# A change to a kernel

A Trainium2 kernel in raw Bass. Each change is traced through the code before it is run; then its result is given, and at the end why.

## The inputs

From the reference program:

~~~python
kernel_name = 'mk_flamingo_gated_d4_seqx_r8_b9ae39'
~~~

The reference program's inputs, by name, type and shape:

~~~text
x: float32 [8, 56, 128]
ctx_1024: float32 [8, 1500, 128]
mask_BxS2_ff1: float32 [8, 1500]
mask_BxS2_bk0: bool [8, 1500]
g_xattn: float32 [4]
g_ffn: float32 [4]
L0_xattn_wq: float32 [128, 128]
L0_xattn_wk: float32 [128, 128]
L0_xattn_wv: float32 [128, 128]
L0_xattn_ln_gamma: float32 [128]
L0_xattn_ln_beta: float32 [128]
L0_xattn_dense_w: float32 [128, 128]
L0_xattn_dense_b: float32 [128]
L0_ffn_w_gate: float32 [512, 128]
L0_ffn_w_up: float32 [512, 128]
L0_ffn_w_down: float32 [128, 512]
L1_xattn_q_w: float32 [128, 128]
L1_xattn_q_b: float32 [128]
L1_xattn_k_w: float32 [128, 128]
L1_xattn_k_b: float32 [128]
L1_xattn_v_w: float32 [128, 128]
L1_xattn_v_b: float32 [128]
L1_xattn_o_w: float32 [128, 128]
L1_xattn_o_b: float32 [128]
L1_ffn_router_w: float32 [16, 128]
L1_ffn_gate_up_w: float32 [16, 128, 256]
L1_ffn_down_w: float32 [16, 128, 128]
L1_ffn_shared_gate_w: float32 [256, 128]
L1_ffn_shared_up_w: float32 [256, 128]
L1_ffn_shared_down_w: float32 [128, 256]
L2_xattn_ln_x_w: float32 [128]
L2_xattn_ln_x_b: float32 [128]
L2_xattn_ln_l_w: float32 [128]
L2_xattn_ln_l_b: float32 [128]
L2_xattn_Wq: float32 [128, 512]
L2_xattn_Wkv: float32 [128, 1024]
L2_xattn_q_scale: float32 [64]
L2_xattn_k_scale: float32 [64]
L2_xattn_Wo: float32 [512, 128]
L2_xattn_ln_o_w: float32 [128]
L2_xattn_ln_o_b: float32 [128]
L2_ffn_w1: float32 [512, 128]
L2_ffn_b1: float32 [512]
L2_ffn_w2: float32 [128, 512]
L2_ffn_b2: float32 [128]
L2_ffn_gamma: float32 [128]
L2_ffn_beta: float32 [128]
L3_xattn_Wv: float32 [128, 128]
L3_xattn_Wk: float32 [128, 128]
L3_xattn_Wq: float32 [128, 128]
L3_xattn_Wo: float32 [128, 128]
L3_xattn_bo: float32 [128]
L3_ffn_gate_w: float32 [8, 128]
L3_ffn_gate_up_w: float32 [8, 1024, 128]
L3_ffn_down_w: float32 [8, 128, 512]
~~~

## The kernel

This version passes the check below. Parts that the changes do not touch are left out, as marked.

~~~python
from contextlib import ExitStack, contextmanager
import numpy as np
import concourse.bass as bass
from concourse import mybir
F32 = mybir.dt.float32
F16 = mybir.dt.float16
BF16 = mybir.dt.bfloat16
U8 = mybir.dt.uint8
ALU = mybir.AluOpType
ACT = mybir.ActivationFunctionType
AX = mybir.AxisListType
D = 128
B = 8
S = 56
N = B * S
NT = 4
TT = N // NT
# ... lines 18 to 24 left out
FF = 512
# ... lines 26 to 60 left out
            rot[i - half, i] = 1.0
    put("rot", rot)
    put("mean", np.ones((D, D)))
    put("hmask", f[:, None] // HD16 == np.arange(16)[None, :])
    num_a, den_a = np.zeros((D, 3, D)), np.zeros((D, 3, D))
    num_b, den_b = np.zeros((D, 2, D)), np.zeros((D, 2, D))
    for g in range(4):
        for h in range(3):
            for d in range(HD16):
                num_a[32 * g + 8 * h + d, h, (3 * g + h) * 8 + d] = 1.0
                den_a[32 * g + 24, h, (3 * g + h) * 8 + d] = 1.0
    for g in range(2):
        for h in range(2):
            for d in range(HD16):
                num_b[32 * g + 8 * h + d, h, (12 + 2 * g + h) * 8 + d] = 1.0
                den_b[32 * g + 16, h, (12 + 2 * g + h) * 8 + d] = 1.0
    put("numA", num_a)
    put("denA", den_a)
    put("numB", num_b)
    put("denB", den_b)
    put("rank", np.tile(16.0 - np.arange(16), (D, 1)))
    put("gmask", f[:, None] // 32 == np.arange(4)[None, :])
    sel = np.zeros((D, 2, 4, D), np.float16)
    for g in range(4):
        for hh in range(4):
            for d in range(HD16):
                src = (4 * g + hh) * 8 + d
                sel[src, 0, g, 32 * hh + 8 + d] = 1.0
                sel[src, 0, g, 32 * hh + 16 + d] = 1.0
                sel[src, 1, g, 32 * hh + 24 + d] = 1.0
    pad = np.zeros((2, 8, C), np.float16)
    pad[0] = 1.0
    return c, sel, pad
A_LOADS = 8
N_LOADS = 14
# ... lines 96 to 105 stand in the diff
    def __init__(self, eng, sem):
        self.eng, self.sem, self.n, self.turns = eng, sem, 0, None
    def step(self, ins):
        ins.then_inc(self.sem, 1)
        self.n += 1
    def sync(self):
        self.eng.wait_ge(self.sem, self.n if self.turns is None else self.turns + self.n)
    def link(self, ins):
        self.step(ins)
        self.sync()
    @contextmanager
    def loop(self, i, per_turn, turns):
        before = self.n
        self.turns = i * per_turn
        yield
        assert self.n - before == per_turn, self.n - before
        self.turns = None
        self.n = before + per_turn * turns
class Count:
    def __init__(self, eng, sem):
        self.eng, self.sem, self.n = eng, sem, 0
    def next(self, k=1):
        self.n += k
        self.eng.wait_ge(self.sem, self.n)
def a_uses(b):
    return 0 if isinstance(b, int) and b == 0 else 21 * b - 12
def build(nc, io, out):
    ctx = ExitStack()
    with ctx:
        def sb(name, shape, dt=F32):
            return ctx.enter_context(nc.sbuf_tensor(name, shape, dt))[tuple(slice(0, n) for n in shape)]
        def sem(name):
            return ctx.enter_context(nc.semaphore(name))
        d_cln = nc.dram_tensor("d_cln", (B, KP, KT * D), F32).ap()
        d_clnT = nc.dram_tensor("d_clnT", (B, D, 2, C), F16).ap()
# ... lines 141 to 146 left out
        ps = ctx.enter_context(nc.psum_tensor("ps", [128, 8, 512], F32))
# ... lines 148 to 225 left out
        big2 = carve([TT, NT, FF])
        big3 = carve([TT, NT, FF])
        zq = carve([TT, NT, D], BF16)
        zqT = carve([D, N], BF16)
        hq = carve([TT, NT, FF], BF16)
        hqT = carve([D, 4, N], BF16)
# ... lines 232 to 241 left out
        kvt = carve([D, B, D])
# ... lines 243 to 286 left out
        q_lo = carve([D, N], F16)
        qst3 = carve([D, B, 4, 4, S], F16)
        p3 = [carve([KP, 16, S]) for _ in range(2)]
        oA = carve([D, B, 3, S])
        oB = carve([64, B, 2, S])
        mx3 = carve([TT, 8, 3])
        m3 = carve([TT, 8])
        sm8 = carve([TT, 8, NT, 8])
        wt3 = carve([TT, NT, 8])
        at[0] = core_end
        h3 = [carve([D, 4, N]) for _ in range(2)]
        wh3 = [carve([D, 2, 2 * FF], F16) for _ in range(2)]
        xTh = carve([D, 2, N], F16)
        ld_c = [sem(f"context_loaded{i}") for i in range(2)]
        ld_a, ld_w = sem("first_weights_loaded"), sem("weights_loaded")
        a_ready, v3_ones = sem("first_weights_ready"), sem("l3_value_blocks_set")
        st = [sem(f"context_results_stored{i}") for i in range(2)]
        a_full, a_free = sem("act_banks_full"), sem("act_banks_free")
        d_full, d_free = sem("dve_banks_full"), sem("dve_banks_free")
        v3_free = sem("value_banks_free")
        wsum_in, wsum = sem("weight_sums_ready"), sem("weight_sums_summed")
        w_ready = sem("weights_ready")
        c_var, c_sd = sem("context_variance"), sem("context_deviation")
        c_hat, c_lned = sem("context_normalised"), sem("context_affine")
        l0_var, l0_sd = sem("l0_variance"), sem("l0_deviation")
        l0_kn, l0_kaff = sem("l0_keys_normalised"), sem("l0_keys_affine")
        l0_w, l0_rhs = sem("l0_value_weights"), sem("l0_rhs_ready")
        l0_kp = sem("l0_kprime_ready")
        k_hi_ready, cln_hi = sem("l3_k_hi_ready"), sem("context_hi_ready")
        qt_hi = sem("l2_queries_hi_ready")
        sq_used = sem("l2_squares_used")
        acc_full, acc_used = sem("kv_sums_full"), sem("kv_sums_used")
        rn_sq, rn_sd = sem("l2_key_squares"), sem("l2_key_norms")
        dve_s, pool_s = sem("dve_steps"), sem("pool_steps")
        pe_passed = sem("tensor_waits_passed")
        operand, product = sem("operand_ready"), sem("product_ready")
# ... lines 323 to 328 stand in the diff
        l1_kv, l1_ak = sem("l1_keys_values_products"), sem("l1_keys_values_copied")
        l1_k, l1_sr = sem("l1_keys_ready"), sem("l1_scores_read")
        l1_kq, l1_s, l1_m = sem("l1_key_blocks"), sem("l1_scores"), sem("l1_shifted")
        l1_p, l1_t, l1_pt = sem("l1_probs"), sem("l1_probs_transposed"), sem("l1_probsT_ready")
        l1_o, l1_on, l1_ot = sem("l1_out"), sem("l1_out_normalised"), sem("l1_out_transposed")
        l1_done = sem("l1_pair_done")
        ex_ld = [sem(f"expert_loaded{i}") for i in range(2)]
        ex_ldd = [sem(f"expert_down_loaded{i}") for i in range(2)]
        ex_hi, ex_split = sem("expert_weights_hi_ready"), sem("expert_weights_split")
        ex_gu, ex_act, ex_h = sem("expert_gate_up"), sem("expert_activated"), sem("expert_hidden")
        ex_dn, ex_w, ex_acc = sem("expert_down"), sem("expert_weighted"), sem("expert_added")
        ld_m = sem("layer_weights_loaded")
        st_m = sem("latents_stored")
        l2_ld = [sem(f"l2_loaded{i}") for i in range(2)]
        l2_s, l2_sc, l2_p, l2_pv = sem("l2_sim"), sem("l2_scaled"), sem("l2_probs"), sem("l2_pv_tile")
        l2_m = sem("l2_joined_matrices")
        ld_rn = sem("latent_key_norms_loaded")
        l2_zero = sem("l2_queries_zeroed")
        l2_on, l2_t, l2_done = sem("l2_out_normalised"), sem("l2_out_transposed"), sem("l2_batch_done")
        l3_ld = [[sem(f"l3_keys_loaded{i}_{u}") for u in range(3)] for i in range(2)]
        l3_ldv = [sem(f"l3_values_loaded{i}") for i in range(2)]
        l3_pad = sem("l3_pad_loaded")
        l3_q, l3_mx, l3_mxd = sem("l3_queries_ready"), sem("l3_max_sim"), sem("l3_max_done")
        l3_dg, l3_sh, l3_row = sem("l3_maxima_ready"), sem("l3_maxima_turned"), sem("l3_shift_rows_ready")
        l3_s, l3_p, l3_pv, l3_o = sem("l3_sim"), sem("l3_probs"), sem("l3_pv_tile"), sem("l3_out_copied")
        l3_done = sem("l3_attention_done")
        st_out = sem("out_stored")
        lat_ready, l3_free, out_ready = sem("latents_ready"), sem("l2_memory_free"), sem("out_ready")
        block = ctx.enter_context(nc.Block())
        def batch(t, b):
            names = "abcd"[:len(t.shape) - 2]
            return t[bass.ds(b, 1)].rearrange("o p " + " ".join(names) + " -> (o p) " + " ".join(names))
        k3_in = d_k3.rearrange("n g e (s d) c -> n s (g e) d c", s=3)
        @block.sync
        def _(sp):
            def load_context(b, p):
# ... lines 365 to 368 left out
            n_first = 4
            first = [(ident, io["cst"][:, 0:D]), (w_l0[:, 0, :], io["L0_wk"]), (w_l0[:, 1, :], io["L0_wv"]),
                     (w_k3, io["L3_wkT"]), (w_v3, io["L3_wvT"]),
                     (em, io["mask"].rearrange("b (p j) -> p b j", j=KT)), (w_k2, io["L2_wk"]),
                     (vec[:, 0:n_first, :], io["vec"][0:n_first].unsqueeze(0).broadcast_to([D, n_first, D]))]
            for dst, src in first:
                sp.dma_start(dst, src).then_inc(ld_a, 16)
            load_context(1, 1)
            rest = [(wraw, io["wquant"]), (cst[:, D:CST_N], io["cst"][:, D:CST_N]),
                    (vec[:, n_first:, :], io["vec"][n_first:].unsqueeze(0)
                     .broadcast_to([D, len(V128) - n_first, D])),
# ... lines 380 to 385 left out
            for dst, src in rest:
                sp.dma_start(dst, src).then_inc(ld_w, 16)
# ... lines 388 to 414 left out
            for dst, name in ((w_kT2, "L2_wkT"), (w_vT2, "L2_wvT"), (w_o2, "L2_wo"), (w_q2, "L2_wq"),
                              (qk_col, "qk_cols")):
                sp.dma_start(dst, io[name]).then_inc(ld_m, 16)
# ... lines 418 to 446 left out
            sp.wait_ge(ln_rstd, RSTD["latent_k"])
# ... lines 448 to 501 left out
        def _(pe):
            op = Count(pe, operand)
            def transposes(src, k):
                for t in range(NT):
                    last = pe.transpose(ps[0:D, k, TT * t:TT * t + TT], src[:, t, :], ident[0:TT, 0:TT])
                last.then_inc(product, 1)
            def by_tokens(srcT, w, k, cols=D):
# ... lines 509 to 511 left out
                mm.then_inc(product, 1)
# ... lines 513 to 532 left out
            def context(b, p, loads, first=False):
# ... lines 534 to 540 left out
                if first:
# ... lines 542 to 548 left out
                if first:
# ... lines 550 to 570 left out
                if first:
# ... lines 572 to 582 left out
            context(0, 0, 1, first=True)
# ... lines 584 to 590 left out
            for b in range(B):
                mm = pe.transpose(ps[0:D, b // 4, D * (b % 4):D * (b % 4) + D], kv_all[:, b, 0:D], ident)
            mm.then_inc(product, 1)
            op.next()
            for b in range(B):
                mm = pe.matmul(ps[0:D, 2 + b // 4, D * (b % 4):D * (b % 4) + D], kvt[:, b, :], w_l0[:, 1, :],
                               start=True, stop=True)
            mm.then_inc(product, 1)
            op.next()
            transposes(z, 4)
            pe.wait_ge(l1_ld, L1_LOADS * 16)
            for t in range(NT):
                last = pe.transpose(ps[0:D, 0, TT * t:TT * t + TT], c56[:, t, :], ident[0:TT, 0:TT])
            last.then_inc(l1_kv, 1)
            op.next()
            by_tokens(xT, w_q0[:, :], 5)
            pe.wait_ge(l1_ak, 1)
            pe.matmul(ps[0:D, 1, 0:N], w_l1[:, 1, :], c56T, start=True, stop=True).then_inc(l1_kv, 1)
            op.next()
            transposes(y2, 4)
            op.next()
            for b in range(B):
                pe.matmul(ps[0:S, 6 + b // 4, D * (b % 4):D * (b % 4) + D], xT[:, S * b:S * b + S], kvm[:, b, :],
                          start=True, stop=True)
                mm = pe.matmul(ps[0:S, 5, 16 * b:16 * b + 16], xT[:, S * b:S * b + S], ksm[:, b, :],
                               start=True, stop=True)
            mm.then_inc(product, 1)
            pe.wait_ge(l1_ak, 2)
            pe.matmul(ps[0:D, 0, 0:N], cs("rot"), k1T, start=True, stop=True).then_inc(l1_kv, 1)
            for b in range(B):
                dst = ps[0:S, 2 + b // 4, D * (b % 4):D * (b % 4) + D]
                pe.matmul(dst, c56T[:, S * b:S * b + S], w_l1[:, 2, :], start=True, stop=False)
                mm = pe.matmul(dst, cs("mean", 1)[:, 0:S], vec[0:1, V128.index("L1_vb"), :], start=False, stop=True)
            mm.then_inc(l1_kv, 1)
            pe.wait_ge(l0_ld, 16)
# ... lines 626 to 632 stand in the diff
                    mm = pe.transpose(zps[:, TT * t:TT * t + TT], zq[:, t, :], ident_h[0:TT, 0:TT])
                mm.then_inc(product, 1)
                op.next()
                for t in range(NT):
                    for m in range(n_first):
# ... lines 638 to 659 stand in the diff
            pe.matmul(ps[0:D, 1, 0:N], w_l1[:, 0, :], xT, start=True, stop=True).then_inc(product, 1)
            op.next()
            pe.matmul(ps[0:D, 2, 0:N], cs("rot"), q1T[:, 0:N], start=True, stop=True).then_inc(product, 1)
            op.next()
            def scores1(i):
                pe.wait_ge(l1_kq, i + 1)
                if i:
                    pe.wait_ge(l1_sr, i)
                for e in range(2):
                    at = (2 * i + e) * S
                    for half in range(2):
                        mm = pe.matmul(ps[64 * e:64 * e + 64, half, 0:8 * S], q1T[:, at:at + 64],
                                       kblk[i % 2][:, e, 8 * half:8 * half + 8, :].rearrange("p h s -> p (h s)"),
                                       start=True, stop=True)
                mm.then_inc(l1_s, 1)
            def turn_probs1(i):
                pe.wait_ge(l1_p, i + 1)
                for h in range(16):
                    mm = pe.transpose(ps[0:S, 2 + h // 4, D * (h % 4):D * (h % 4) + D], pr1[i % 2][:, h, :], ident)
                mm.then_inc(l1_t, 1)
            def out1(i):
                pe.wait_ge(l1_pt, i + 1)
                if i:
                    pe.wait_ge(l1_on, i)
                for e in range(2):
                    for h in range(16):
                        mm = pe.matmul(ps[64 * e:64 * e + 64, 6, 9 * h:9 * h + 9], pT1[:, h, 64 * e:64 * e + 64],
                                       v1[:, 2 * i + e, h, :], start=True, stop=True)
                mm.then_inc(l1_o, 1)
            def turn_out1(i):
                pe.wait_ge(l1_on, i + 1)
                if i:
                    pe.wait_ge(l1_done, i)
                pe.transpose(ps[0:D, 7, 0:D], o1, ident).then_inc(l1_ot, 1)
            scores1(0)
# ... lines 695 to 746 left out
            for w in (w_q2, w_k2):
                for t in range(NT):
                    mm = pe.matmul(ps[0:TT, t if w is w_q2 else 4 + t, :], xT[:, TT * t:TT * t + TT], w,
                                   start=True, stop=True)
                    if w is w_q2 or t == NT - 1:
                        mm.then_inc(product, 1)
# ... lines 753 to 757 left out
            mm.then_inc(product, 1)
            op.next()
            for h in range(H8):
                mm = pe.matmul(ps[0:D, (4 + h) % 8, 0:N], w_kT2[:, h // 2, :], qT2[:, h, :], start=True, stop=True)
                if h % 4 == 3:
                    mm.then_inc(product, 1)
# ... lines 764 to 774 left out
            def pv2(b, p, t):
                rows = KP if t < KT else S
                pe.wait_ge(l2_p, (KT + 1) * b + t + 3)
                for c in range(4):
                    dst = ps[0:TT, 4 + 2 * p, 129 * c:129 * c + 129] if c < 3 else ps[0:TT, 5 + 2 * p, 0:129]
                    mm = pe.matmul(dst, pexp[(t + p) % 2][0:rows, TT * c:TT * c + TT], cln_s[p][0:rows, t, :],
                                   start=(t == 0 and c in (0, 3)), stop=(t == KT), skip_group_check=True)
                mm.then_inc(l2_pv, 1)
            def turn2(b):
                pe.wait_ge(l2_on, b)
                pe.wait_ge(l2_done, b)
                for c in range(4):
                    mm = pe.transpose(ps[0:D, 2, TT * c:TT * c + TT], onrm[:, c, :], ident[0:TT, 0:TT])
                mm.then_inc(l2_t, 1)
            def batch2(b, p, loads, first=False, more=True):
                for t in range(KT + 1):
                    if t + 2 <= KT:
                        sim2(b, p, t + 2)
                    elif more:
                        if t + 2 == KT + 1:
                            pe.wait_ge(l2_ld[1 - p], 80 * loads)
                        sim2(b + 1, 1 - p, t + 1 - KT)
                    pv2(b, p, t)
                    if t == 4 and not first:
                        turn2(b)
            pe.wait_ge(l2_ld[0], 80)
            sim2(0, 0, 0)
            sim2(0, 0, 1)
            batch2(0, 0, 1, first=True)
            batch2(1, 1, 2)
            with pe.Fori(1, B // 2 - 1) as i:
                for p in range(2):
                    batch2(2 * i + p, p, i + 1 + p)
            batch2(B - 2, 0, B // 2)
            batch2(B - 1, 1, None, more=False)
            turn2(B)
            pe.wait_ge(l2_done, B + 1)
            for t in range(NT):
                for h in range(H8):
# ... lines 814 to 820 stand in the diff
            pe.matmul(ps[0:D, 1, 0:N], w_q3[:, :], xT, start=True, stop=True).then_inc(product, 1)
            op.next()
            for g in range(4):
                pe.matmul(ps[0:D, g, 0:N], sel[:, 0, g, :], q_hi, start=True, stop=False)
                mm = pe.matmul(ps[0:D, g, 0:N], sel[:, 1, g, :], q_lo, start=False, stop=True)
            mm.then_inc(product, 1)
            def max_sim(bn, pn, u, loads):
                third, pair = u // 8, u % 8
                if pair == 0:
                    pe.wait_ge(l3_ld[pn][third], 64 * loads)
                pe.wait_ge(l3_mxd, 24 * bn + u + 1)
                q = qst3[:, bass.ds(bn, 1), pair // 2, 2 * (pair % 2):2 * (pair % 2) + 2, :]
                pe.matmul(ps[0:TT, MAX_BANKS[u % 3], 0:500], q.rearrange("p o h q -> p (o h q)"),
                          kst[pn][:, pair // 2, 500 * third:500 * third + 500],
                          start=True, stop=True).then_inc(l3_mx, 1)
            def turn_maxima(bn):
                pe.wait_ge(l3_dg, bn + 1)
                pe.transpose(ps[0:8, MAX_BANKS[0], 0:TT], m3, ident[0:TT, 0:TT]).then_inc(l3_sh, 1)
            def sim3(b, p, t):
                pe.wait_ge(l3_p, KT * b + t + 1)
                for g in range(4):
                    mm = pe.matmul(ps[0:KP, 2 * (t % 2) + g // 2, 224 * (g % 2):224 * (g % 2) + 224],
                                   kst[p][:, g, KP * t:KP * t + KP],
                                   qst3[:, bass.ds(b, 1), g, :, :].rearrange("p o h q -> p (o h q)"),
                                   start=True, stop=True)
                mm.then_inc(l3_s, 1)
            def pv3(b, p, t):
                pe.wait_ge(l3_p, KT * b + t + 3)
                for g in range(4):
                    pe.matmul(ps[32 * g:32 * g + 32, 6, 0:168], v3s[p][:, t, 32 * g:32 * g + 32],
                              p3[t % 2][:, 3 * g:3 * g + 3, :].rearrange("p h q -> p (h q)"),
                              start=(t == 0), stop=(t == KT - 1), skip_group_check=True)
                for g in range(2):
                    mm = pe.matmul(ps[32 * g:32 * g + 32, 6, 168:280], v3s[p][:, t, 128 + 32 * g:160 + 32 * g],
                                   p3[t % 2][:, 12 + 2 * g:14 + 2 * g, :].rearrange("p h q -> p (h q)"),
                                   start=False, stop=(t == KT - 1), skip_group_check=True)
# ... lines 857 to 893 left out
            mm.then_inc(product, 1)
# ... lines 895 to 916 left out
            def expert3(e, p, i, first=False):
                pe.wait_ge(ex_split, e + 1)
                for c in range(4):
                    pe.wait_ge(ex_h, E1 + 4 * e + c)
                    gate_up3(e, p, c)
                    if c == 1 and not first:
                        down3(e - 1, 1 - p, i + p)
            expert3(0, 0, 0, first=True)
# ... lines 925 to 930 left out
        def _(act):
# ... lines 932 to 947 left out
            def context(b, p, loads, first=False, more=True):
# ... lines 949 to 952 left out
                if first:
# ... lines 954 to 965 left out
                if first:
                    act.wait_ge(v3_ones, 4)
                for u in range(3):
                    act.wait_ge(d_full, 9 * b + 3 + u + 1)
                    src = ps[0:KP, 3 + u, :].rearrange("p (j n) -> p j n", j=4)
                    dst = v3[p][:, 4 * u:4 * u + 4, :]
                    act.copy(dst[:, :, 0:128].rearrange("p j (g c) -> p j g c", c=32)[:, :, :, 0:24],
                             src[:, :, 0:96].rearrange("p j (g c) -> p j g c", c=24))
                    act.copy(dst[:, :, 128:192].rearrange("p j (g c) -> p j g c", c=32)[:, :, :, 0:16],
# ... lines 975 to 981 left out
                if first:
# ... lines 983 to 988 left out
            context(0, 0, 1, first=True)
# ... lines 990 to 1006 left out
            act.wait_ge(product, PRODUCT["ffn0_in"])
# ... lines 1008 to 1042 left out
            for t in range(NT):
                act.wait_ge(product, PRODUCT["latent_q"] + t)
                act.activation(big2[:, t, :], ps[0:TT, t, :], ACT.Square).then_inc(from_act, 1)
            act.wait_ge(to_act, 2)
            act.activation(qss[:, 2, :], qss[:, 0, :], ACT.Sqrt).then_inc(from_act, 1)
            act.wait_ge(product, PRODUCT["latent_k"])
            for t in range(NT):
                act.activation(big3[:, t, :], ps[0:TT, 4 + t, :], ACT.Square).then_inc(from_act, 1)
            act.wait_ge(product, PRODUCT["latent_qT"])
            act.wait_ge(l2_zero, 1)
            act.copy(qT2[64:D, 1::2, :], ps[64:D, 0:4, 0:N]).then_inc(from_act, 1)
            for half in range(2):
                act.wait_ge(product, PRODUCT["queries2"] + half)
# ... lines 1056 to 1068 left out
            for t in range(NT):
                act.wait_ge(to_act, 3 + t)
                act.activation(big2[:, t, :], big[:, t, :], ACT.Gelu).then_inc(from_act, 1)
# ... lines 1072 to 1104 left out
        def _(pool):
# ... lines 1106 to 1140 left out
            def key_blocks(i):
                for e in range(2):
                    at = (2 * i + e) * S
                    ins = pool.tensor_tensor(kblk[i % 2][:, e], k1T[:, at:at + S].unsqueeze(1)
                                             .broadcast_to([D, 16, S]), cs("hmask").unsqueeze(2)
                                             .broadcast_to([D, 16, S]), ALU.mult)
                    if e == 0:
                        ch.link(ins)
                ins.then_inc(l1_kq, 1)
# ... lines 1150 to 1190 left out
        def _(dve):
            ch = Chain(dve, dve_s)
            product_in, act_in = Count(dve, product), Count(dve, from_act)
            rstd_in = Count(dve, ln_rstd)
            def tt(out, a, b, op):
                return dve.tensor_tensor(out, a, b, op)
            def over(col, shape):
                return col.unsqueeze(2).broadcast_to(shape)
            def signal(s, after=None):
                ch.sync()
                if after:
                    dve.wait_ge(operand, after)
                dve.nop().then_inc(s, 1)
            def layernorm(src, dst, eps, gain=None, bias=None):
                for t in range(NT):
                    ch.step(dve.bn_stats(lnst[:, t, :], src[:, t, :]))
                ch.sync()
                for t in range(NT):
                    ch.step(dve.bn_aggr(lnmv[:, t, :], lnst[:, t, :]))
                ch.sync()
                dve.tensor_scalar(lnve, lnmv[:, :, 1], eps, None, ALU.add).then_inc(ln_var, 1)
                if gain:
                    for t in range(NT):
                        ch.step(dve.scalar_tensor_tensor(dst[:, t, :], src[:, t, :], lnmv[:, t, 0:1],
                                                         spread(gain)[:, t, :], ALU.subtract, ALU.mult))
                    ch.sync()
                rstd_in.next()
                for t in range(NT):
                    if gain:
                        ch.step(dve.scalar_tensor_tensor(dst[:, t, :], dst[:, t, :], lnrs[:, t:t + 1],
                                                         spread(bias)[:, t, :], ALU.mult, ALU.add))
                    else:
                        ch.step(dve.tensor_scalar(dst[:, t, :], src[:, t, :], lnmv[:, t, 0:1], lnrs[:, t:t + 1],
                                                  ALU.subtract, ALU.mult))
                ch.sync()
            def residual(k, src):
                ch.link(dve.scalar_tensor_tensor(x[:, :, :], src, tg[0:TT, k:k + 1], x[:, :, :],
                                                 ALU.mult, ALU.add))
# ... lines 1229 to 1235 stand in the diff
                ch.link(dve.tensor_scalar(acol[:, 1, :], acol[:, 1, :], 127.0, None, ALU.mult))
                for row, m in scales:
                    ch.step(dve.tensor_scalar(acol[:, row, :], acol[:, 0, :], 1.0 / 127.0, mw[0:TT, m:m + 1],
                                              ALU.mult, ALU.mult))
                for t in range(NT):
                    ch.step(dve.tensor_scalar(tmp[:, t, :], src[:, t, :], acol[:, 1, t:t + 1], MAGIC,
# ... lines 1242 to 1248 stand in the diff
            dve.nop().then_inc(l0_kn, 1)
            dve.nop().then_inc(l2_sc, 2)
            dve.nop().then_inc(l2_done, 1)
            dve.nop().then_inc(l2_pv, 2)
            dve.nop().then_inc(l3_mxd, 3)
            dve.nop().then_inc(l3_pv, 2)
            dve.nop().then_inc(l3_o, 1)
            dve.nop().then_inc(ex_h, 1)
            dve.nop().then_inc(ex_w, 2)
            dve.nop().then_inc(acc_full, 1)
            dve.wait_ge(ld_a, A_LOADS * 16)
            ch.step(tt(em2, em, em, ALU.mult))
            ch.link(dve.tensor_reduce(colv, w_l0, AX.X, ALU.add))
            ch.link(dve.tensor_scalar(colv, colv, 1.0 / D, None, ALU.mult))
            ch.step(tt(w_l0, w_l0, over(colv, [D, 2, D]), ALU.subtract))
            ch.link(dve.tensor_copy(w_k2h[:, 0, :], w_k2))
            ch.step(tt(w_k2h[:, 1, :], w_k2, w_k2h[:, 0, :], ALU.subtract))
            signal(a_ready)
            def scales_and_masks():
                dve.wait_ge(ld_w, N_LOADS * 16)
                dve.tensor_reduce(mw, wraw, AX.X, ALU.add, apply_absolute_value=True).then_inc(wsum_in, 1)
                ch.step(dve.tensor_copy(ident_h, ident))
                ch.step(dve.tensor_copy(gm4, cs("gmask")))
                ch.link(tt(qks[:, 0, :], qks[:, 0, :], qks[:, 1, :], ALU.mult))
                ch.link(dve.tensor_reduce(lbias, qks[:, 0, :], AX.X, ALU.max, apply_absolute_value=True))
                ch.link(dve.tensor_scalar(lbias, lbias, -8.0, None, ALU.mult))
                ch.link(dve.tensor_copy(kbias, kmask))
                ch.link(dve.tensor_scalar(kbias, kbias, -1.0, -NEG, ALU.add, ALU.mult))
                ch.link(dve.tensor_scalar(kbias, kbias, lbias[0:KP, 0:1], None, ALU.add))
                dve.wait_ge(wsum, 1)
                ch.link(dve.tensor_scalar(mw, ps[0:D, 7, 0:5], 1.0 / (D * FF), 1e-5, ALU.mult, ALU.max))
                ch.link(dve.reciprocal(wscale, mw))
                for m in range(5):
                    ch.step(dve.tensor_scalar(wraw[:, m, :], wraw[:, m, :], wscale[:, m:m + 1], MAGIC,
                                              ALU.mult, ALU.add))
# ... lines 1284 to 1310 left out
            def context(b, p, loads, first=False, more=True):
# ... lines 1312 to 1315 left out
                for j in range(KT):
                    ins = dve.tensor_scalar(cln[p][:, j, :], c_in[p][:, j, :], sm[:, 3, j:j + 1],
                                            sm[:, 6, j:j + 1], ALU.subtract, ALU.mult)
                    if j < KT - 1:
                        ch.step(ins)
                ins.then_inc(c_hat, 1)
                if not first:
# ... lines 1323 to 1338 left out
                for j in range(KT):
                    ins = dve.scalar_tensor_tensor(kn[:, j, :], kraw[:, j, :], r[:, j, 0:1],
                                                   spread("L0_g", KP, 1)[:, 0, :], ALU.mult, ALU.mult)
                    if j < KT - 1:
                        ch.step(ins)
                ins.then_inc(l0_kn, 1)
                if first:
# ... lines 1346 to 1355 left out
            context(0, 0, 1, first=True)
# ... lines 1357 to 1367 left out
            dve.nop().then_inc(operand, 1)
# ... lines 1369 to 1372 left out
            product_in.next()
            dve.tensor_copy(kvt.rearrange("p b n -> p (b n)"), ps[0:D, 0:2, :].rearrange("p k n -> p (k n)"))\
                .then_inc(operand, 1)
            signal(operand, after=OPERAND["kvt"])
            product_in.next()
# ... lines 1378 to 1382 left out
            blk = cs("blk").unsqueeze(1).broadcast_to([D, B, D])
            ch.step(tt(kvm, kvm, blk, ALU.mult))
            ch.step(tt(ksm, cs("hmask").unsqueeze(1).broadcast_to([D, B, 16]),
                       kv_all[:, :, D:D + 1].broadcast_to([D, B, 16]), ALU.mult))
            turned(xT, 4)
            product_in.next()
            ch.link(dve.tensor_copy(y.rearrange("p t n -> p (t n)"), ps[0:TT, 5, :]))
            layernorm(y, y2, 1e-6, "L0_g", "L0_b")
            dve.tensor_scalar(y2, y2, 0.0, 1e-6, ALU.max, ALU.add).then_inc(operand, 1)
            turned(xT, 4)
            product_in.next()
            ch.link(dve.tensor_scalar(rd0, ps[0:S, 5, 0:D].rearrange("p (b h) -> p b h", b=B), 1e-6, None, ALU.add))
            ch.link(dve.reciprocal(rd0, rd0))
            tt(at0.rearrange("p b (h e) -> p (b h) e", h=16), ps[0:S, 6:8, :].rearrange("p k (h e) -> p (k h) e", e=8),
               over(rd0.rearrange("p b h -> p (b h)"), [S, D, 8]), ALU.mult).then_inc(l0_att, 1)
            dve.wait_ge(l1_kv, 3)
            ch.step(tt(xT3, ps[0:D, 0, 0:N], cs("sink"), ALU.mult))
            ch.link(tt(k1T, k1T, cs("cosk"), ALU.mult))
            tt(k1T, k1T, xT3, ALU.add).then_inc(l1_k, 1)
            ch.step(dve.memset(v1[:, :, :, HD16:HD16 + 1], 1.0))
            ch.step(dve.memset(q1T[:, N:N + 8], 0.0))
            turned(xT2, 4)
            product_in.next()
            ch.link(tt(y, ps[0:TT, 0, :].rearrange("p (t n) -> p t n", t=NT), spread("L0_db"), ALU.add))
            layernorm(y, y, 1e-6, "L0_g", "L0_b")
            act_in.next()
            residual(0, y)
            layernorm(x, z, 1e-5)
            quantise(z, y, zq, ((2, 0), (3, 1)))
            product_in.next()
            dve.tensor_copy(zqT, ps[0:D, 0, 0:256].bitcast(BF16)[:, 0:N]).then_inc(operand, 1)
            product_in.next()
            for t in range(NT):
                act_in.next()
                ch.step(dve.scalar_tensor_tensor(big2[:, t, :], ps[0:TT, 4 + t, :], acol[:, 3, t:t + 1],
# ... lines 1418 to 1431 stand in the diff
                    if bias:
                        ch.step(dve.scalar_tensor_tensor(y[:, t, :], src, acol[:, scale_row, t:t + 1],
                                                         spread(bias)[:, t, :], ALU.mult, ALU.add))
# ... lines 1435 to 1441 stand in the diff
            signal(operand)
            turned(xT, 0)
            product_in.next()
            q1 = q1T[:, 0:N]
            dve.tensor_scalar(q1, ps[0:D, 1, 0:N], w_col1[:, 0:1], None, ALU.add).then_inc(operand, 1)
            product_in.next()
            ch.step(tt(xT3, ps[0:D, 2, 0:N], cs("sinq"), ALU.mult))
            ch.link(tt(q1, q1, cs("cosq"), ALU.mult))
            tt(q1, q1, xT3, ALU.add).then_inc(operand, 1)
            def shift1(i):
                sc = sc1[i % 2]
                dve.wait_ge(l1_s, i + 1)
                if i > 1:
                    dve.wait_ge(l1_p, i - 1)
                tt(sc.rearrange("p (k h) s -> p k h s", k=2), ps[:, 0:2, 0:8 * S]
                   .rearrange("p k (h s) -> p k h s", h=8),
                   cs("causal").unsqueeze(1).unsqueeze(1).broadcast_to([D, 2, 8, S]), ALU.add).then_inc(l1_sr, 1)
                dve.wait_ge(l1_sr, i + 1)
                ch.link(dve.tensor_reduce(m1[:, 0, :], sc, AX.X, ALU.max))
                tt(sc, sc, over(m1[:, 0, :], [D, 16, S]), ALU.subtract).then_inc(l1_m, 1)
            def normalise1(i):
                dve.wait_ge(l1_o, i + 1)
                if i:
                    dve.wait_ge(l1_ot, i)
                src = ps[:, 6, 0:H16 * (HD16 + 1)].rearrange("p (h d) -> p h d", h=H16)
                ch.link(dve.reciprocal(m1[:, 1, :], src[:, :, HD16]))
                tt(o1.rearrange("p (h d) -> p h d", h=H16), src[:, :, 0:HD16],
                   over(m1[:, 1, :], [D, H16, HD16]), ALU.mult).then_inc(l1_on, 1)
            shift1(0)
            shift1(1)
            for i in range(NT):
                if i + 2 < NT:
                    shift1(i + 2)
                if i == 2:
                    dve.wait_ge(rn_sd, 1)
                    ch.step(dve.reciprocal(rn_flat, rn_flat))
                normalise1(i)
            product_in.next()
# ... lines 1480 to 1494 left out
            signal(operand)
            turned(xT, 0)
            product_in.next()
# ... lines 1498 to 1501 left out
            def weigh(e, p, weight, first):
                dve.wait_ge(ex_dn, first + e + 1)
                dve.wait_ge(ex_acc, first + e + 1)
# ... lines 1505 to 1533 left out
            dve.nop().then_inc(operand, 1)
            for p in range(2):
                ch.step(dve.memset(cln_s[p][:, :, D:D + 1], 1.0))
            product_in.next()
            dve.tensor_copy(xT, ps[0:D, 0, 0:N]).then_inc(operand, 1)
            dve.wait_ge(operand, OPERAND["latentsT"])
# ... lines 1540 to 1542 left out
            product_in.next(4)
            act_in.next(4)
            ch.link(dve.tensor_reduce(qss[:, 0, :], big2.rearrange("p t (h d) -> p (t h) d", h=H8), AX.X, ALU.add))
# ... lines 1546 to 1549 left out
            tt(bigf, ps[0:TT, 0:4, :].rearrange("p t (h d) -> p (t h) d", h=H8),
               over(qss[:, 2, :], [TT, NT * H8, HD8]), ALU.mult).then_inc(operand, 1)
            product_in.next(2)
# ... lines 1553 to 1555 left out
            signal(operand)
            for h in range(H8):
                if h % 4 == 0:
                    product_in.next()
                dve.wait_ge(qt_hi, h + 1)
                ch.step(tt(qtT[:, 1, h, :], ps[0:D, (4 + h) % 8, 0:N], qtT[:, 0, h, :], ALU.subtract))
            signal(operand)
# ... lines 1563 to 1583 left out
                dve.tensor_copy(ctxT[:, :, bass.ds(b * S, S)],
                                ps[0:D, 2, 0:N].rearrange("p (h q) -> p h q", h=H8)).then_inc(l2_done, 1)
            def batch2(b, p, first=False):
                for t in range(KT + 1):
                    if t == KT and first:
                        dve.wait_ge(ld_rn, 16)
                    scale2(b, p, t)
                    if first and t == 1:
                        ch.link(dve.tensor_reduce(qss[:, 1, :], big3.rearrange("p t (h d) -> p (t h) d", h=H8),
                                                  AX.X, ALU.add))
                        dve.tensor_scalar(qss[:, 1, :], qss[:, 1, :], 1e-24, None, ALU.max).then_inc(ln_var, 1)
                    if not first and t == 3:
                        normalise2(b - 1, 1 - p)
                    if not first and t == 6:
                        features2(b - 1)
            batch2(0, 0, first=True)
            rstd_in.next()
            batch2(1, 1)
            with dve.Fori(0, B // 2 - 1) as i, ch.loop(i, 2 * 3, B // 2 - 1):
                for p in range(2):
                    batch2(2 * i + 2 + p, p)
            normalise2(B - 1, 1)
            features2(B - 1)
            product_in.next()
            ch.link(dve.tensor_copy(y.rearrange("p t n -> p (t n)"), ps[0:TT, 0, :]))
            signal(l3_free)
            layernorm(y, y, 1e-5, "L2_ow", "L2_ob")
            residual(2, y)
            layernorm(x, z, 1e-5)
            layernorm(z, z, 1e-5, "L2f_g", "L2f_be")
            quantise(z, y, zq, ((2, 3),))
            product_in.next()
            dve.tensor_copy(zqT, ps[0:D, 0, 0:256].bitcast(BF16)[:, 0:N]).then_inc(operand, 1)
            product_in.next()
            for t in range(NT):
# ... lines 1619 to 1625 stand in the diff
            signal(operand)
            turned(xT, 0)
            product_in.next()
            ch.link(dve.tensor_scalar(xT2, ps[0:D, 1, 0:N], float(D) ** -0.5, None, ALU.mult))
            ch.link(dve.tensor_copy(q_hi, xT2))
            tt(q_lo, xT2, q_hi, ALU.subtract).then_inc(operand, 1)
            product_in.next()
            ch.step(dve.tensor_copy(q3, ps[0:D, 0:4, 0:N]))
            signal(l3_free)
            def maxima(bn):
                for u in range(24):
                    dve.wait_ge(l3_mx, 24 * bn + u + 1)
                    dve.tensor_reduce(mx3[:, u % 8, u // 8:u // 8 + 1], ps[0:TT, MAX_BANKS[u % 3], 0:500], AX.X, ALU.max)\
                        .then_inc(l3_mxd, 1)
                dve.wait_ge(l3_mxd, 24 * bn + 27)
                dve.tensor_reduce(m3, mx3, AX.X, ALU.max, negate=True).then_inc(l3_dg, 1)
                dve.wait_ge(l3_sh, bn + 1)
                tt(qst3[0:8, bass.ds(bn, 1)].rearrange("p o g (a h) q -> p (o g a) (h q)", a=2),
                   ps[0:8, MAX_BANKS[0], 0:TT].unsqueeze(1).broadcast_to([8, 8, TT]),
                   over(ident[0:8, 0:8], [8, 8, TT]), ALU.mult).then_inc(l3_row, 1)
            def outputs(b):
                dve.wait_ge(l3_pv, KT * (b + 1) + 2)
                at_b = bass.ds(b, 1)
                ch.link(dve.tensor_copy(oA[:, at_b].rearrange("p o h q -> p (o h q)"), ps[0:D, 6, 0:168]))
                dve.tensor_copy(oB[:, at_b].rearrange("p o h q -> p (o h q)"), ps[0:64, 6, 168:280])\
                    .then_inc(l3_o, 1)
            maxima(0)
            with dve.Fori(0, B // 2 - 1) as i, ch.loop(i, 2 * 1, B // 2 - 1):
                for p in range(2):
                    maxima(2 * i + p + 1)
                    outputs(2 * i + p)
            maxima(B - 1)
            outputs(B - 2)
            outputs(B - 1)
            product_in.next()
            ch.link(dve.reciprocal(xT3, ps[0:D, 1, 0:N]))
            tt(xT2, ps[0:D, 0, 0:N], xT3, ALU.mult).then_inc(operand, 1)
            product_in.next()
# ... lines 1664 to 1667 left out
            signal(operand)
# ... lines 1669 to 1671 left out
            product_in.next()
            ch.step(dve.tensor_copy(xTh[:, 0, :], ps[0:D, 0, 0:N]))
            dve.tensor_copy(xT, ps[0:D, 0, 0:N]).then_inc(operand, 1)
            ch.sync()
            dve.wait_ge(operand, OPERAND["x3T"])
            ch.link(tt(xTh[:, 1, :], xT, xTh[:, 0, :], ALU.subtract))
            split_lo3(0, 0)
            product_in.next()
# ... lines 1680 to 1682 left out
            def expert3(e, p, first=False, more=True, between=None):
                for c in range(4):
# ... lines 1685 to 1690 left out
                    if c == (3 if between else 1) and not first:
                        weigh(e - 1, 1 - p, wt3[:, :, bass.ds(e - 1, 1)], E1)
            expert3(0, 0, first=True)
# ... lines 1694 to 1773 left out
~~~

## The check

Each version is built for the chip and then run in the instruction-level simulator with its race detector on. The run must end, and the outputs must be finite and agree with the reference within bounds. A version can fail by a data race, a semaphore race, a deadlock, NaN or inf, wrong values, a read of memory that it has not written, or a refusal by the build. The simulator fills memory that was never written with NaN and refuses most reads of bytes that still belong to an earlier tile.

## Change 1, to the kernel above

~~~diff
--- before.py
+++ after.py
@@ -96,10 +96,10 @@
 L1_LOADS = 5
 SQ = 6
 G1 = 3
-PRODUCT = {"ffn0_in": 10, "latent_q": 20, "latent_k": 24, "latent_qT": 25, "queries2": 26}
+PRODUCT = {"ffn0_in": 10, "latent_q": 19, "latent_k": 23, "latent_qT": 24, "queries2": 25}
 RSTD = {"latent_k": 9}
 MAX_BANKS = (4, 5, 7)
-OPERAND = {"kvt": 2, "latentsT": 19, "x3T": 32}
+OPERAND = {"kvt": 2, "latentsT": 17, "x3T": 28}
 V128 = ["L0_g", "L0_b", "L2_xw", "L2_xb", "L0_db", "L1_vb", "L1_ob", "L2_lw", "L2_lb", "L2_ow", "L2_ob",
         "L2f_b2", "L2f_g", "L2f_be", "L3_bo"]
 class Chain:
@@ -323,6 +323,7 @@
         to_act, from_act = sem("act_input_ready"), sem("act_output_ready")
         ln_var, ln_rstd = sem("variance_ready"), sem("rstd_ready")
         ctx_done = sem("context_pass_done")
+        h_rows, h_turned, h_cols = sem("hidden_tile_ready"), sem("hidden_tile_turned"), sem("hidden_tile_copied")
         l0_att = sem("l0_attention_ready")
         l0_st, l0_ld = sem("l0_attention_stored"), sem("l0_attention_loaded")
         l1_ld = sem("l1_loaded")
@@ -626,7 +627,7 @@
             transposes(y2, 4)
             op.next()
             by_tokens(xT2, w_d0[:, :], 0)
-            def quantised_ffn(first, n_first, second):
+            def quantised_ffn(n, first, n_first, second):
                 op.next()
                 zps = ps[0:D, 0, 0:256].bitcast(BF16)
                 for t in range(NT):
@@ -638,22 +639,25 @@
                         mm = pe.matmul(ps[0:TT, t + 4 * m, :], zqT[:, TT * t:TT * t + TT], wquant[:, first + m, :],
                                        start=True, stop=True)
                 mm.then_inc(product, 1)
-                op.next()
-                for c in range(4):
-                    hps = ps[0:D, c // 2, 256 * (c % 2):256 * (c % 2) + 256].bitcast(BF16)
-                    for t in range(NT):
+                def turn_hidden(t):
+                    pe.wait_ge(h_rows, NT * n + t + 1)
+                    for c in range(4):
+                        hps = ps[0:D, c // 2, 256 * (c % 2):256 * (c % 2) + 256].bitcast(BF16)
                         mm = pe.transpose(hps[:, TT * t:TT * t + TT], hq[:, t, D * c:D * c + D],
                                           ident_h[0:TT, 0:TT])
-                mm.then_inc(product, 1)
-                op.next()
+                    mm.then_inc(h_turned, 1)
+                turn_hidden(0)
                 for t in range(NT):
+                    if t + 1 < NT:
+                        turn_hidden(t + 1)
+                    pe.wait_ge(h_cols, NT * n + t + 1)
                     for c in range(4):
                         mm = pe.matmul(ps[0:TT, 2, D * t:D * t + D], hqT[:, c, TT * t:TT * t + TT],
                                        wquant[:, second, D * c:D * c + D], start=(c == 0), stop=(c == 3))
                 mm.then_inc(product, 1)
             pe.wait_ge(w_ready, 1)
             pe.wait_ge(l1_ak, 3)
-            quantised_ffn(0, 2, 2)
+            quantised_ffn(0, 0, 2, 2)
             op.next()
             transposes(z, 0)
             op.next()
@@ -814,7 +818,7 @@
                     mm = pe.matmul(ps[0:TT, 0, D * t:D * t + D], ctxT[:, h, TT * t:TT * t + TT], m2[:, h, :],
                                    start=(h == 0), stop=(h == H8 - 1))
             mm.then_inc(product, 1)
-            quantised_ffn(3, 1, 4)
+            quantised_ffn(1, 3, 1, 4)
             op.next()
             transposes(z, 0)
             op.next()
@@ -1229,7 +1233,7 @@
             def turned(dst, k):
                 product_in.next()
                 dve.tensor_copy(dst, ps[0:D, k, 0:N]).then_inc(operand, 1)
-            def quantise(src, tmp, dst, scales):
+            def quantise(src, tmp, dst, scales, ffn=None):
                 ch.link(dve.tensor_reduce(acol[:, 0, :], src, AX.X, ALU.max, apply_absolute_value=True))
                 ch.link(dve.tensor_scalar(acol[:, 0, :], acol[:, 0, :], 1e-5, None, ALU.max))
                 ch.link(dve.reciprocal(acol[:, 1, :], acol[:, 0, :]))
@@ -1242,7 +1246,17 @@
                                               ALU.mult, ALU.add))
                 ch.sync()
                 ch.link(dve.tensor_scalar(tmp, tmp, MAGIC, -128.0, ALU.subtract, ALU.max))
-                dve.tensor_scalar(dst, tmp, 127.0, None, ALU.min).then_inc(operand, 1)
+                if ffn is None:
+                    dve.tensor_scalar(dst, tmp, 127.0, None, ALU.min).then_inc(operand, 1)
+                    return
+                turned_ps = ps[0:D, 0:2, :].bitcast(BF16).rearrange("p k (c n) -> p (k c) n", c=2)
+                for t in range(NT + 1):
+                    if t < NT:
+                        dve.tensor_scalar(dst[:, t, :], tmp[:, t, :], 127.0, None, ALU.min).then_inc(h_rows, 1)
+                    if t:
+                        dve.wait_ge(h_turned, NT * ffn + t)
+                        dve.tensor_copy(hqT[:, :, TT * (t - 1):TT * t], turned_ps[:, :, TT * (t - 1):TT * t])\
+                            .then_inc(h_cols, 1)
             dve.nop().then_inc(d_free, 3)
             dve.nop().then_inc(sq_used, SQ)
             dve.nop().then_inc(acc_used, 2)
@@ -1418,14 +1432,6 @@
                                                  big[:, t, :], ALU.mult, ALU.mult))
             ch.sync()
             def down(scale_row, bias=None):
-                for c in range(4):
-                    if c == 0:
-                        product_in.next()
-                    ins = dve.tensor_copy(hqT[:, c, :], ps[0:D, c // 2, 256 * (c % 2):256 * (c % 2) + 256]
-                                          .bitcast(BF16)[:, 0:N])
-                    if c < 3:
-                        ch.step(ins)
-                ins.then_inc(operand, 1)
                 product_in.next()
                 for t in range(NT):
                     src = ps[0:TT, 2, D * t:D * t + D]
@@ -1435,7 +1441,7 @@
                     else:
                         ch.step(dve.tensor_scalar(y[:, t, :], src, acol[:, scale_row, t:t + 1], None, ALU.mult))
                 ch.sync()
-            quantise(big2, big3, hq, ((4, 2),))
+            quantise(big2, big3, hq, ((4, 2),), ffn=0)
             down(4)
             residual(4, y)
             layernorm(x, z, 1e-5)
@@ -1619,7 +1625,7 @@
                 dve.scalar_tensor_tensor(big[:, t, :], ps[0:TT, t, :], acol[:, 2, t:t + 1], b1v[0:TT, :],
                                          ALU.mult, ALU.add).then_inc(to_act, 1)
             act_in.next(4)
-            quantise(big2, big3, hq, ((4, 4),))
+            quantise(big2, big3, hq, ((4, 4),), ffn=1)
             down(4, "L2f_b2")
             residual(6, y)
             layernorm(x, z, 1e-5)
~~~

### Trace

1. The diff in order.
 - Constants: `PRODUCT` entries after `ffn0_in` drop by 1. `OPERAND` "latentsT" goes 19 to 17, "x3T" 32 to 28.
 - Three new semaphores: `h_rows`, `h_turned`, `h_cols`.
 - `quantised_ffn` gains `n`. Its hidden transposes are regrouped by tile t, writing banks 0 and 1. Each tile waits on `h_rows` and increments `h_turned`. The down matmuls into bank 2 wait on `h_cols` per tile. Two `op.next()` and one `product` increment go.
 - The two calls pass n = 0 and n = 1.
 - `quantise` gains `ffn`. With it, the final min runs per tile into `hq` and is interleaved with a per-tile copy from banks 0:2 into `hqT`.
 - `down` loses the four hqT copies, one `product_in.next()` and one `operand` increment.
 - The two hidden `quantise` calls pass `ffn=0` and `ffn=1`.

2. Do the shared counts still agree? Per FFN the `product` increments were three (first matmul group with its zq transposes counted apart, hidden transposes, down): zq transposes 1, up matmuls 1, hidden transposes 1, down 1. The hidden one is removed, leaving 3. DVE loses exactly one `product_in.next()`, the one in `down`. `latent_q`, `latent_k`, `latent_qT` and `queries2` follow the first FFN only, so minus 1 each is right, and "ffn0_in": 10 precedes the removal.

3. `operand` per FFN: the hidden `quantise` increment and the last hqT copy increment are both gone, minus 2. "latentsT" follows one FFN: 19 - 2 = 17. "x3T" follows two: 32 - 4 = 28. "kvt" precedes both. On PE two `op.next()` are removed per FFN, while the one at the head of `quantised_ffn` and the one after the zq transposes stay with their producers. The counts match.

4. New semaphore values, FFN 0. DVE: t=0 does min tile 0, `h_rows`=1. t=1 does min tile 1, `h_rows`=2, then waits `h_turned`>=1 and copies tile 0, `h_cols`=1. t=2: `h_rows`=3, waits `h_turned`>=2, `h_cols`=2. t=3: `h_rows`=4, waits 3. t=4: no min, waits 4, `h_cols`=4. PE: tile 0 waits 1, tile 1 waits 2, then the matmuls of tile 0 wait `h_cols`>=1, tile 2 waits `h_rows`>=3, and so on; the last matmuls wait `h_cols`>=4. For n=1 the bases are 4: waits 5 to 8 on each. Is there a cycle? DVE needs `h_turned` t, for which PE needs `h_rows` t and, for tile t-1 >= 2, the matmuls of tile t-3, hence `h_cols` t-2. DVE has given all of these earlier. There is no cycle.

5. Could two increments meet one wait in a harmful order? `h_rows` and `h_cols` are raised by DVE alone and `h_turned` by PE alone. DVE is strict FIFO and matmuls complete in program order, so the sums carry the intended meaning.

6. Shapes. `ps[0:D, 0:2, :].bitcast(BF16)` is [128, 2, 1024]. Splitting with c=2 gives [128, 4, 512]. Group c starts at bank c//2, bf16 column 512*(c%2), which is fp32 column 256*(c%2), the same place `hps` takes. Columns TT*(t-1) to TT*t with TT=112 reach at most 448 of 512. The destination `hqT[:, :, 112*(t-1):112*t]` is [128, 4, 112], equal to the source. The transposes have even length, unit step and start at 224-byte multiples, so the paired-half-word rule in the Trainium skill's PSUM page puts every element at its own address. DVE may read bf16 from PSUM. Every operand is legal.

7. Are banks 0 and 1 free before `turn_hidden(0)`? In FFN 0 banks 0 to 3 hold the gate result and banks 4 to 7 the up result. DVE takes `act_in.next()` for each t, then `ch.sync()`, before it enters `quantise`. In FFN 1 DVE reads bank t and raises `to_act`, ACT waits `3 + t`, and DVE waits `act_in.next(4)` before quantising. The first `h_rows` increment follows these waits. ACT's reads of the FFN 0 banks lie in left-out lines, but DVE's per-tile ACT waits are consistent with them. This start holds.

8. What orders the copy of tile 0 against the transposes of tile 1? On DVE, the order is:
 `dve.tensor_scalar(dst[:, 1, :], ...)` raising `h_rows` to 2, then `dve.wait_ge(h_turned, 1)`, then the copy reading `turned_ps[:, :, 0:112]` in banks 0 and 1, all 128 partitions.
 On PE, `turn_hidden(1)` follows `turn_hidden(0)` and waits only `pe.wait_ge(h_rows, 2)`. It then writes columns 112 to 224 of each of the four groups, in banks 0 and 1, all 128 partitions.
 When the min of tile 1 completes, `h_rows` is 2. `h_turned` may already be 1. The copy and the four transposes then become ready together.

9. Could some other wait separate them? The transposes do not wait for `h_cols`>=1; that wait stands after `turn_hidden(1)` in PE order. The copy waits for `h_turned`>=1, given by tile 0, and not for 2. So neither direction is ordered. The bytes are disjoint (columns 0 to 112 against 112 to 224), but bank and quadrants are the same. The Trainium skill's PSUM page says a TensorE write and a VectorE read on one bank and quadrant at once raise `PSUM_COLLISION`, even at disjoint columns, and that guarding must go by bank and quadrant.

10. Middle trip: PE's `turn_hidden(2)` waits `h_rows`>=3 after the tile 0 matmuls; DVE's copy of tile 1 waits `h_turned`>=2, already given, and follows the increment to 3. PE may transpose tile 2 while DVE copies tile 1 in the same banks. The same holds for tile 3 against the copy of tile 2. The last copy, of tile 3, meets only PE's bank 2 matmuls, which is clear. FFN 1 repeats the three overlaps.

11. How did the replaced code stand here? It raised `product` once, after all sixteen transposes, and `down` waited for it, so no transpose ran beside a copy. The latent query copy shows the same care: ACT takes only partitions 64 and up of `ps[64:D, 0:4, 0:N]`. The per-tile overlap is new with this change.

12. Remaining places. The down matmuls for tile t read `hqT` columns t after `h_cols` t+1, while DVE writes other columns. Bank 2 opens each tile's group at c=0 and closes at c=3, and transposes clear bits only in banks 0 and 1, so sums are sound. `hq[:, t]` is written before `h_rows`. The min reads `tmp` after `ch.link`. DVE's read of bank 2 in `down` follows `product`. Later ACT writes to `big3` follow PE's final `h_rows` and `h_cols` waits through `product`. Values would be right if no collision occurred.

13. Weighing: counts, shapes and progress all hold, and no byte is shared. The one fault is in banks 0 and 1, where PE transposes of tile t+1 and DVE's copy of tile t have no order. They are released by the same increment, so overlap is likely from the first FFN. The forecast is a reported PSUM bank conflict; the remaining doubt is whether the detector counts disjoint columns.

Verdict before the run: it fails with a data race (chance of passing: 9 in 100).

### Result

The version failed with a data race.

~~~text
PsumBankConflict: PSUM bank conflict (core 0): DVE READ(ps) and the earlier PE WRITE(ps) both use PSUM bank 0, partitions 0-31, and nothing orders them: the earlier instruction is PE instruction #885 and engine DVE is only synchronized with PE instructions through #883.
Prior Instruction I-1456 :  PE Matmult out=[dt.bfloat16@ps_set+624:[[8192, 128], [1, 112]]] in=[dt.bfloat16@ident_h_set:[[128, 112], [1, 112]], dt.bfloat16@arena_set+19648:[[70200, 112], [1, 128]]] start_tensor_calc=True stop_tensor_calc=True is_transpose=True tile_size=(128, 128) tile_position=(0, 0) 
Current Instruction I-6632 : DVE TensorCopy wait:S[hidden_tile_turned]>=1 out=[dt.bfloat16@arena_set+21056:[[70200, 128], [448, 4], [1, 112]]] in=[dt.bfloat16@ps_set:[[8192, 128], [512, 4], [1, 112]]]  update:S[hidden_tile_copied]++1
~~~

## Trying a fix

Steps 8 and 9 found this. The copy waits `hidden_tile_turned>=1`, covering PE through #883; #885 writes `ps_set+624` = 512 + 112, group 1 of tile 1, bank 0. Each tile needs 448 bf16 columns, so alternating whole tiles between banks 0 and 1 keeps the overlap.

~~~diff
--- before.py
+++ after.py
@@ -642,7 +642,7 @@
                 def turn_hidden(t):
                     pe.wait_ge(h_rows, NT * n + t + 1)
+                    hps = ps[0:D, t % 2, 0:256].bitcast(BF16)
                     for c in range(4):
-                        hps = ps[0:D, c // 2, 256 * (c % 2):256 * (c % 2) + 256].bitcast(BF16)
-                        mm = pe.transpose(hps[:, TT * t:TT * t + TT], hq[:, t, D * c:D * c + D],
+                        mm = pe.transpose(hps[:, TT * c:TT * c + TT], hq[:, t, D * c:D * c + D],
                                           ident_h[0:TT, 0:TT])
                     mm.then_inc(h_turned, 1)
@@ -1250,5 +1250,4 @@
                     dve.tensor_scalar(dst, tmp, 127.0, None, ALU.min).then_inc(operand, 1)
                     return
-                turned_ps = ps[0:D, 0:2, :].bitcast(BF16).rearrange("p k (c n) -> p (k c) n", c=2)
                 for t in range(NT + 1):
                     if t < NT:
@@ -1256,5 +1255,6 @@
                     if t:
                         dve.wait_ge(h_turned, NT * ffn + t)
-                        dve.tensor_copy(hqT[:, :, TT * (t - 1):TT * t], turned_ps[:, :, TT * (t - 1):TT * t])\
+                        turned_ps = ps[0:D, (t - 1) % 2, 0:256].bitcast(BF16)[:, 0:4 * TT]
+                        dve.tensor_copy(hqT[:, :, TT * (t - 1):TT * t], turned_ps.rearrange("p (c n) -> p c n", c=4))\
                             .then_inc(h_cols, 1)
             dve.nop().then_inc(d_free, 3)
~~~

The copy of tile t and the transposes of tile t+1 now use different banks. Tile t+2 returns to the bank of tile t only after PE has waited for `h_cols` of tile t, and bank 2 stays with the down matmuls. Both FFNs share the code, and no count changes. The remaining risks are the rearranged bf16 view and some fault that the first conflict hid; neither looks likely. Chance of passing: 90 in 100.

The patched version passed the check.

In the run that passed, no unordered access by two engines to one bank was reported, in either FFN (the patched version was not run on a chip). The patch cures the fault and adds no wait: `turn_hidden(t + 2)` already follows PE's wait for the `h_cols` increment of tile t. No overlap or part of the change is given up, and both `quantised_ffn` calls share the mended lines.

## Why change 1 failed

The rule comes from the message and the Trainium skill's PSUM page: two engines on one bank and quadrant need ordering, even on disjoint columns. By that page a chip raises `PSUM_COLLISION` when the two accesses coincide, and the reads may then be wrong. Before the change, the single `product` increment after all sixteen transposes kept the copies behind them.

The trace in hindsight. The forecast was right. Steps 8 and 9 decided it.

Step 2 is false in "the `product` increments were three": its own list has four (zq transposes, up, hidden transposes, down), leaving three, so the constants still match. Step 13 is false in "released by the same increment": `h_rows` 2 releases the transposes, while the copy waits on `h_turned` 1.

Step 6 is false in "start at 224-byte multiples", which holds only within a group: #885 starts 624 bf16 elements, or 1248 bytes, into the tensor's row. That is still a 4-byte boundary, so the step's conclusion stands.

Step 7 leaned on left-out ACT lines for banks 0 to 3. The result settles step 13's doubt: the checker does count disjoint columns.

To carry over. When a phase with one semaphore handoff is split into per-tile handoffs, compare the PSUM banks and quadrants of the producer's next tile with those the consumer is still reading. Disjoint columns of one bank and quadrant do not separate any two of TensorE, VectorE and ScalarE.
